# Semaphore wait thresholds across all five engine programs: the helper that skipped non-positive waits is removed, and the count functions clamp at zero

A Trainium2 kernel in raw Bass, reviewed for correctness before it was run.

## The reference

~~~python
import numpy as np
import jax
import jax.numpy as jnp
def _softmax(x, axis=-1):
    return jax.nn.softmax(x, axis=axis)
def _gelu(x):
    return jax.nn.gelu(x, approximate=True)
def _silu(x):
    return jax.nn.silu(x)
def _sigmoid(x):
    return jax.nn.sigmoid(x)
def _layernorm(x, axis=-1, eps=1e-05):
    m = jnp.mean(x, axis=axis, keepdims=True)
    v = jnp.var(x, axis=axis, keepdims=True)
    return (x - m) / jnp.sqrt(v + eps)
def _scatter_add(tgt, idx, src, axis=0):
    return tgt.at[idx].add(src)
def _segment_sum(src, seg, n):
    return jax.ops.segment_sum(src, seg, n)
kernel_name = 'mk_adj_resnorm_d1_adj_r2_a34b3f'
def setup_inputs(seed: int=0):
    np.random.seed(seed)
    _w = jnp.asarray
    def _rec_inputs():
        import jax
        import jax.numpy as jnp
        _gk = jax.random.key(seed)
        x = -0.000929 + 1 * jax.random.normal(jax.random.fold_in(_gk, 1), (8, 1024, 128), jnp.float32)
        _a = jax.random.bernoulli(jax.random.fold_in(_gk, 2), 0.015625, (8, 1024, 1024))
        adj = _a.astype(jnp.int32)
        return (x, adj)
    x, adj = _rec_inputs()
    def _L0_gnn_setup():
        import jax, jax.numpy as jnp
        import numpy as np
        B, N, E, H = (2, 1024, 128, 4)
        DK = E // H
        key = jax.random.key(seed)
        ks = jax.random.split(key, 7)
        xav = lambda k, shape, fan_in, fan_out: jax.random.uniform(k, shape, minval=-1.0, maxval=1.0, dtype=jnp.float32) * np.sqrt(6.0 / (fan_in + fan_out))
        return {'node_embeddings': jax.random.normal(ks[0], (B, N, E), dtype=jnp.float32), 'adjacency_matrices': jax.random.randint(ks[1], (B, N, N), 0, 2, dtype=jnp.int32), 'Wq': xav(ks[2], (H, E, DK), E, DK), 'Wk': xav(ks[3], (H, E, DK), E, DK), 'Wv': xav(ks[4], (H, E, DK), E, DK), 'Wo': xav(ks[5], (E, E), E, E), 'bo': jnp.zeros((E,), dtype=jnp.float32)}
    _L0_gnn_all = _L0_gnn_setup()
    _L0_gnn_in = {k: v for k, v in _L0_gnn_all.items() if k in ('Wq', 'Wk', 'Wv', 'Wo', 'bo')}
    del _L0_gnn_all
    return {'x': x, 'adj': adj, 'L0_gnn_Wq': _L0_gnn_in['Wq'], 'L0_gnn_Wk': _L0_gnn_in['Wk'], 'L0_gnn_Wv': _L0_gnn_in['Wv'], 'L0_gnn_Wo': _L0_gnn_in['Wo'], 'L0_gnn_bo': _L0_gnn_in['bo']}
def reference(x, adj, L0_gnn_Wq, L0_gnn_Wk, L0_gnn_Wv, L0_gnn_Wo, L0_gnn_bo):
    import jax
    import jax.numpy as jnp
    def _L0_gnn_ref(node_embeddings, adjacency_matrices, Wq, Wk, Wv, Wo, bo):
        import jax, jax.numpy as jnp
        import numpy as np
        B, N, E, H = (2, 1024, 128, 4)
        DK = E // H
        Q = jnp.einsum('bnd,hde->bhne', node_embeddings, Wq)
        K = jnp.einsum('bnd,hde->bhne', node_embeddings, Wk)
        V = jnp.einsum('bnd,hde->bhne', node_embeddings, Wv)
        scale = 1.0 / np.sqrt(DK).astype(np.float32)
        scores = jnp.einsum('bhne,bhme->bhnm', Q, K) * scale
        mask = adjacency_matrices[:, None, :, :] > 0
        scores = jnp.where(mask, scores, -jnp.inf)
        attn = jax.nn.softmax(scores, axis=-1)
        heads = jnp.einsum('bhnm,bhme->bhne', attn, V)
        concat = heads.transpose(0, 2, 1, 3).reshape(node_embeddings.shape[0], node_embeddings.shape[1], E)
        return concat @ Wo.T + bo
    x = _layernorm(x + _L0_gnn_ref(x, adj, L0_gnn_Wq, L0_gnn_Wk, L0_gnn_Wv, L0_gnn_Wo, L0_gnn_bo), axis=-1)
    return x
_drawn_inputs = setup_inputs
def setup_inputs(seed=0):
    import zlib
    import numpy as np
    out = dict(_drawn_inputs(seed))
    spreads = {'L0_gnn_bo': (0.0, 0.1)}
    factors = {}
    for name, (base, spread) in spreads.items():
        noise = np.random.default_rng([zlib.crc32(name.encode()), seed]).standard_normal(out[name].shape)
        drawn = base * np.exp(spread * noise) if base else spread * noise
        out[name] = jnp.asarray(drawn.astype(out[name].dtype))
    for name, factor in factors.items():
        out[name] = (out[name] * factor).astype(out[name].dtype)
    return out
~~~

## The kernel before

This version passed the check below.

~~~python
from contextlib import ExitStack
import concourse.bass as bass
from concourse import mybir
F32 = mybir.dt.float32
F32R = mybir.dt.float32r
BF16 = mybir.dt.bfloat16
I32 = mybir.dt.int32
ALU = mybir.AluOpType
ACT = mybir.ActivationFunctionType
P = 128
MASKED = -1e30
LOWEST = -1e20
EPS = 1e-5
def build_kernel(nc, x, adj, wq, wk, wv, wo_t, bo, out):
    B, N, E = x.shape
    H = wq.shape[1] // 32
    DK = E // H
    SCALE = float(DK) ** -0.5
    HALF = 512
    STEPS = B * N // HALF
    NB = HALF // P
    MT = N // P
    TILES = MT * H
    RING = 2
    SHIFT_ROW = 3 * DK
    STACK_DMAS = 3 * H * 2
    assert (E, H, DK, N) == (128, 4, 32, 1024)
    x_blocks = x.rearrange("b (t p) e -> (b t) p e", p=P)
    adj_blocks = adj.rearrange("b (t p) m -> (b t) p m", p=P)
    x_steps = x.rearrange("b (t c p) e -> (b t) p c e", p=P, c=NB)
    out_steps = out.rearrange("b (t c p) e -> (b t) p c e", p=P, c=NB)
    x_graphs = x.rearrange("b (t p) e -> b p t e", p=P)
    def order(s):
        after = {j: [] for j in range(TILES)}
        if s < STEPS - 1:
            for i in range(NB * H):
                after[i * 26 // (NB * H)].append(("max", i // H, i % H))
            after[28].append(("shift",))
        if s % 2 == 0 and s < STEPS - 2:
            after[5].append(("x_t",))
            after[9].append(("q",))
            after[12].append(("k",))
            after[15].append(("v",))
        if s >= 1:
            after[3].append(("drain",))
            for c in range(NB):
                after[5 + 2 * c].append(("recip", c))
            after[21].append(("project",))
            after[26].append(("norm",))
        items = []
        for j in range(TILES):
            items.append(("scores", j))
            if j % H == H - 1:
                g = j // H - 1
                if g >= 0:
                    items.append(("values", s, g))
                elif s >= 1:
                    items.append(("values", s - 1, MT - 1))
            items += after[j]
        return items
    JOBS = ("max", "shift", "x_t", "q", "k", "v", "project")
    BEFORE = [("x_t",), ("q",), ("k",), ("v",)] + [("max", c, h) for c in range(NB) for h in range(H)] + [("shift",)]
    AFTER = [("values", STEPS - 1, MT - 1), ("drain",)] + [("recip", c) for c in range(NB)] + [("project",), ("norm",)]
    def jobs_in(items):
        return sum(i[0] in JOBS for i in items)
    first_job = {-1: 0, 0: jobs_in(BEFORE)}
    for s in range(STEPS):
        first_job[s + 1] = first_job[s] + jobs_in(order(s))
    LOOP = 3
    PER = first_job[6] - first_job[2]
    assert PER == first_job[10] - first_job[6] == first_job[14] - first_job[10] and PER % 2 == 0
    shift_dram = nc.dram_tensor("shift_dram", (H * NB, P), F32, kind="Internal").ap()
    with ExitStack() as ctx:
        def sb(name, shape, dt):
            return ctx.enter_context(nc.sbuf_tensor(name, shape, dt))
        def sem(name):
            return ctx.enter_context(nc.semaphore(name))
        ident = sb("ident", [P, P], F32)
        ident_bf = sb("ident_bf", [P, P], BF16)
        ones = sb("ones", [P, DK], F32)
        wq_sb = sb("wq_sb", [P, P], F32)
        wk_sb = sb("wk_sb", [P, P], F32)
        wv_sb = sb("wv_sb", [P, P], F32)
        wo_sb = sb("wo_sb", [P, P], F32)
        bo_sb = sb("bo_sb", [P, NB, E], F32)
        minus_half = sb("minus_half", [P, NB], F32)
        adj_in = sb("adj_in", [P, NB, N], I32)
        mask = sb("mask", [P, 4, NB, N], BF16)
        x_in = sb("x_in", [P, MT, E], F32)
        x_t = sb("x_t", [P, N], F32)
        q_hi = sb("q_hi", [P, N], F32R)
        q_lo = sb("q_lo", [P, N], F32R)
        k_hi = sb("k_hi", [P, N], F32R)
        k_lo = sb("k_lo", [P, N], F32R)
        q_stack = [sb(f"q_stack{i}", [SHIFT_ROW + 1, 2, H, HALF], F32R) for i in range(2)]
        k_stack = [sb(f"k_stack{i}", [SHIFT_ROW + 1, H, N], F32R) for i in range(2)]
        values = [sb(f"values{i}", [P, MT, P], F32) for i in range(2)]
        masked_scores = sb("masked_scores", [P, 2, N], BF16)
        row_max = sb("row_max", [P, H, NB], F32)
        shift_t = sb("shift_t", [H * NB, P], F32R)
        probs = sb("probs", [P, RING, H, HALF], F32)
        heads_sum = sb("heads_sum", [P, HALF], F32)
        denoms = sb("denoms", [P, HALF], F32)
        recips = sb("recips", [P, HALF], F32)
        concat = sb("concat", [P, HALF], F32)
        x_res = sb("x_res", [P, NB, E], F32)
        res_bias = sb("res_bias", [P, NB, E], F32)
        y = sb("y", [P, NB, E], F32)
        stats = sb("stats", [P, NB, 6], F32)
        moments = sb("moments", [P, NB, 2], F32)
        var_eps = sb("var_eps", [P, NB], F32)
        rstd = sb("rstd", [P, NB], F32)
        y_norm = sb("y_norm", [P, 2, NB, E], F32)
        job = [ctx.enter_context(nc.psum_tensor(f"job{i}", [P, N], F32)) for i in range(2)]
        scores = [ctx.enter_context(nc.psum_tensor(f"scores{i}", [P, HALF], F32)) for i in range(2)]
        heads_acc = ctx.enter_context(nc.psum_tensor("heads_acc", [P, HALF], F32))
        denom_acc = ctx.enter_context(nc.psum_tensor("denom_acc", [P, HALF], F32))
        weights_loaded = sem("weights_loaded")
        x_loaded = sem("x_loaded")
        res_loaded = sem("res_loaded")
        adj_loaded = [sem(f"adj_loaded{i}") for i in range(NB)]
        stacks_loaded = sem("stacks_loaded")
        shift_out = sem("shift_out")
        shift_loaded = sem("shift_loaded")
        stored = [sem(f"stored{i}") for i in range(2)]
        fills = sem("fills")
        consts = sem("consts")
        masks_made = sem("masks_made")
        job_full = [sem(f"job_full{i}") for i in range(2)]
        job_free = [sem(f"job_free{i}") for i in range(2)]
        scores_ready = sem("scores_ready")
        probs_ready = sem("probs_ready")
        values_done = sem("values_done")
        x_t_ready = sem("x_t_ready")
        hi_ready = sem("hi_ready")
        v_ready = sem("v_ready")
        lo_ready = sem("lo_ready")
        shift_t_ready = sem("shift_t_ready")
        drained = sem("drained")
        recips_ready = sem("recips_ready")
        res_bias_ready = sem("res_bias_ready")
        concat_ready = sem("concat_ready")
        stats_ready = sem("stats_ready")
        moments_ready = sem("moments_ready")
        var_ready = sem("var_ready")
        rstd_ready = sem("rstd_ready")
        norm_ready = sem("norm_ready")
        waited = sem("waited")
        block = ctx.enter_context(nc.Block())
        def count(turn, s, per, more=0):
            n = per * s + more
            return n if isinstance(turn, int) else turn * (4 * per) + n
        def graphs(turn, s, per, more=0):
            n = per * (s // 2) + more
            return n if isinstance(turn, int) else turn * (2 * per) + n
        def wait(eng, semaphore, value):
            if not isinstance(value, int) or value > 0:
                eng.wait_ge(semaphore, value)
        def settle(eng, turn):
            if not isinstance(turn, int):
                eng.sem_inc(waited, 1)
        def uses(turn, n):
            return n // 2 if isinstance(turn, int) else turn * (PER // 2) + n // 2
        def run(eng, part):
            def items(turn, s, listed):
                n = first_job[s]
                for item in listed:
                    part(turn, s, item, n)
                    n += item[0] in JOBS
            items(0, -1, BEFORE)
            for s in range(2):
                items(0, s, order(s))
            with eng.Fori(0, LOOP) as turn:
                for s in range(2, 6):
                    items(turn, s, order(s))
            for s in range(4 * LOOP + 2, STEPS):
                items(0, s, order(s))
            items(0, STEPS, AFTER)
        @block.sync
        def _(sp):
            def load_adj(step, c, before, masks):
                wait(sp, masks_made, masks)
                sp.dma_start(adj_in[:, c, :], before).then_inc(adj_loaded[c], 16)
            sp.dma_start(x_in[:], x_graphs[0]).then_inc(x_loaded, 16)
            sp.dma_start(wq_sb[:], wq).then_inc(weights_loaded, 16)
            sp.dma_start(wk_sb[:], wk).then_inc(weights_loaded, 16)
            for c in range(NB):
                sp.dma_start(adj_in[:, c, :], adj_blocks[c]).then_inc(adj_loaded[c], 16)
            sp.dma_start(wv_sb[:], wv).then_inc(weights_loaded, 16)
            sp.dma_start(wo_sb[:], wo_t).then_inc(weights_loaded, 16)
            for c in range(NB):
                sp.dma_start(bo_sb[:, c, :], bo.partition_broadcast(P)).then_inc(weights_loaded, 16)
            def stacks(turn, s, which):
                hi, lo = (q_hi, q_lo) if which == "q" else (k_hi, k_lo)
                par = ((s + 2) // 2) % 2
                wait(sp, lo_ready, graphs(turn, s + 2, 2, 1 if which == "q" else 2))
                settle(sp, turn)
                if s >= 1:
                    wait(sp, scores_ready, count(turn, s, TILES))
                    settle(sp, turn)
                for row, part in enumerate((hi, lo, hi) if which == "q" else (hi, hi, lo)):
                    for h in range(H):
                        src = part[DK * h:DK * h + DK, :].bitcast(F32)
                        if which == "q":
                            dst = q_stack[par][DK * row:DK * row + DK, :, h, :].bitcast(F32)
                            src = src.rearrange("p (t n) -> p t n", t=2)
                        else:
                            dst = k_stack[par][DK * row:DK * row + DK, h, :].bitcast(F32)
                        sp.dma_start(dst, src).then_inc(stacks_loaded, 16)
            def part(turn, s, item, n):
                if item == ("scores", 0) and s % 2 == 0 and s < STEPS - 2:
                    wait(sp, x_t_ready, graphs(turn, s + 2, 1))
                    settle(sp, turn)
                    sp.dma_start(x_in[:], x_graphs[graphs(turn, s + 2, 1)]).then_inc(x_loaded, 16)
                if item[0] in "qk":
                    stacks(turn, s if s >= 0 else -2, item[0])
                if item[0] == "v" and s == -1:
                    more_adj(turn, -1)
                if item == ("scores", 0) and s < STEPS - 2:
                    more_adj(turn, s)
                if item[0] == "shift":
                    wait(sp, shift_t_ready, count(turn, s + 1, 1, 1))
                    settle(sp, turn)
                    sp.dma_start(shift_dram, shift_t[:].bitcast(F32)).then_inc(shift_out, 16)
                    wait(sp, shift_out, count(turn, s + 1, 16, 16))
                    settle(sp, turn)
                    dst = q_stack[((s + 1) // 2) % 2][SHIFT_ROW:SHIFT_ROW + 1, (s + 1) % 2, :, :]
                    sp.dma_start(dst.bitcast(F32).rearrange("p h n -> p (h n)"),
                                 shift_dram.rearrange("(o r) n -> o (r n)", o=1)).then_inc(shift_loaded, 16)
                if item == ("scores", 2):
                    wait(sp, res_bias_ready, count(turn, s, 1))
                    settle(sp, turn)
                    sp.dma_start(x_res[:], x_steps[count(turn, s, 1)]).then_inc(res_loaded, 16)
                if item[0] == "norm":
                    wait(sp, norm_ready, count(turn, s, NB))
                    k = (s - 1) % 2
                    settle(sp, turn)
                    sp.dma_start(out_steps[count(turn, s, 1, -1)], y_norm[:, k]).then_inc(stored[k], 16)
            def more_adj(turn, s):
                for c in range(NB):
                    wait(sp, masks_made, count(turn, s, NB, NB + c + 1))
                    settle(sp, turn)
                    sp.dma_start(adj_in[:, c, :], adj_blocks[count(turn, s, NB, 2 * NB + c)]).then_inc(adj_loaded[c], 16)
            run(sp, part)
            for k in range(2):
                sp.wait_ge(stored[k], 16 * STEPS // 2)
        @block.gpsimd
        def _(pool):
            for k, t in enumerate((ident, ident_bf)):
                nc.gpsimd.memset(t[:], 0.0).then_inc(consts, 1)
                pool.wait_ge(consts, 2 * k + 1)
                nc.gpsimd.affine_select(out=t[:], in_=t[:], compare_op=ALU.not_equal, fill=1.0, base=0,
                                        pattern=[[-1, P]], channel_multiplier=1).then_inc(consts, 1)
            def make_mask(turn, s, c):
                wait(pool, adj_loaded[c], count(turn, s, 16, 16))
                if s >= 4:
                    wait(pool, scores_ready, count(turn, s - 3, TILES))
                settle(pool, turn)
                nc.gpsimd.tensor_scalar(mask[:, s % 4, c, :], adj_in[:, c, :], 0, MASKED,
                                        ALU.is_le, ALU.mult).then_inc(masks_made, 1)
            def part(turn, s, item, n):
                if s == -1:
                    if item[0] == "x_t":
                        for c in range(NB):
                            make_mask(turn, 0, c)
                    return
                if s == 0 and item == ("scores", 0):
                    for c in range(NB):
                        make_mask(turn, 1, c)
                if item[0] == "scores" and item[1] in (2, 11, 17, 23) and s < STEPS - 2:
                    make_mask(turn, s + 2, (2, 11, 17, 23).index(item[1]))
                if item[0] == "drain":
                    wait(pool, res_loaded, count(turn, s, 16))
                    pool.wait_ge(weights_loaded, 16 * 8)
                    wait(pool, moments_ready, count(turn, s - 1, NB))
                    nc.gpsimd.tensor_tensor(res_bias[:], x_res[:], bo_sb[:], ALU.add).then_inc(res_bias_ready, 1)
                if item == ("recip", NB - 1):
                    wait(pool, recips_ready, count(turn, s, NB))
                    wait(pool, drained, count(turn, s, 2))
                    nc.gpsimd.tensor_tensor(concat[:], heads_sum[:], recips[:], ALU.mult).then_inc(concat_ready, 1)
                if item[0] == "norm":
                    wait(pool, moments_ready, count(turn, s, NB))
                    if s > 1:
                        wait(pool, norm_ready, count(turn, s - 1, NB))
                    settle(pool, turn)
                    nc.gpsimd.tensor_scalar(var_eps[:], moments[:, :, 1], EPS, None, ALU.add).then_inc(var_ready, 1)
                    wait(pool, var_ready, count(turn, s, 1))
                    pool.wait_ge(fills, 4)
                    nc.gpsimd.tensor_tensor(rstd[:], var_eps[:], minus_half[:], ALU.pow).then_inc(rstd_ready, 1)
            run(pool, part)
        @block.tensor
        def _(pe):
            pe.wait_ge(fills, 4)
            pe.wait_ge(consts, 4)
            pe.wait_ge(weights_loaded, 16 * 8)
            def part(turn, s, item, n):
                kind = item[0]
                if kind == "scores":
                    mt, h = item[1] // H, item[1] % H
                    par, half = (s // 2) % 2, s % 2
                    t = item[1]
                    if t == 0:
                        wait(pe, shift_loaded, count(turn, s, 16, 16))
                    wait(pe, probs_ready, count(turn, s, TILES, t - 1))
                    bank = scores[t % 2]
                    nc.tensor.matmul(bank[:], k_stack[par][:, h, mt * P:mt * P + P], q_stack[par][:, half, h, :],
                                     start=True, stop=False, skip_group_check=True)
                    for c in range(NB):
                        last = nc.tensor.matmul(bank[:, c * P:c * P + P], mask[:, s % 4, c, mt * P:mt * P + P],
                                                ident_bf[:], start=False, stop=(c == NB - 1), skip_group_check=True)
                    last.then_inc(scores_ready, 1)
                if kind == "values":
                    at, g = item[1], item[2]
                    d = at - s
                    wait(pe, probs_ready, count(turn, s, TILES, d * TILES + H * (g + 1)))
                    if g == 0:
                        wait(pe, drained, count(turn, s, 2))
                        wait(pe, v_ready, graphs(turn, s - s % 2, 1, 1))
                    for h in range(H):
                        nc.tensor.matmul(heads_acc[DK * h:DK * h + DK, :],
                                         values[(at // 2) % 2][:, g, DK * h:DK * h + DK], probs[:, g % RING, h, :],
                                         start=(g == 0), stop=(g == MT - 1))
                    for h in range(H):
                        last = nc.tensor.matmul(denom_acc[DK * h:DK * h + DK, :], ones[:], probs[:, g % RING, h, :],
                                                start=(g == 0), stop=(g == MT - 1))
                    last.then_inc(values_done, 1)
                if kind not in JOBS:
                    return
                slot = n % 2
                wait(pe, job_free[slot], uses(turn, n))
                if kind == "max":
                    c, h = item[1:]
                    nxt = s + 1
                    if (c, h) == (0, 0) and nxt % 2 == 0:
                        wait(pe, stacks_loaded, graphs(turn, nxt, 16 * STACK_DMAS, 16 * STACK_DMAS))
                    q_t, k_t = q_stack[(nxt // 2) % 2], k_stack[(nxt // 2) % 2]
                    for i in range(2):
                        last = nc.tensor.matmul(job[slot][:, i * HALF:i * HALF + HALF],
                                                q_t[0:SHIFT_ROW, nxt % 2, h, c * P:c * P + P],
                                                k_t[0:SHIFT_ROW, h, i * HALF:i * HALF + HALF], start=True, stop=True)
                elif kind == "shift":
                    wait(pe, job_free[1 - slot], uses(turn, n + 1))
                    last = nc.tensor.transpose(job[slot][0:H * NB, 0:P], row_max[:], ident[:])
                elif kind == "x_t":
                    wait(pe, x_loaded, graphs(turn, s + 2 if s >= 0 else 0, 16, 16))
                    for t in range(MT):
                        last = nc.tensor.transpose(job[slot][:, t * P:t * P + P], x_in[:, t, :], ident[:])
                elif kind in "qk":
                    if kind == "q":
                        wait(pe, x_t_ready, graphs(turn, s + 2 if s >= 0 else 0, 1, 1))
                    for i in range(2):
                        last = nc.tensor.matmul(job[slot][:, i * HALF:i * HALF + HALF], (wq_sb if kind == "q" else wk_sb)[:],
                                                x_t[:, i * HALF:i * HALF + HALF], start=True, stop=True)
                elif kind == "v":
                    for t in range(MT):
                        last = nc.tensor.matmul(job[slot][:, t * P:t * P + P], x_t[:, t * P:t * P + P], wv_sb[:],
                                                start=True, stop=True)
                elif kind == "project":
                    wait(pe, concat_ready, count(turn, s, 1))
                    for c in range(NB):
                        last = nc.tensor.matmul(job[slot][:, c * E:c * E + E], concat[:, c * P:c * P + P], wo_sb[:],
                                                start=True, stop=True)
                last.then_inc(job_full[slot], 1)
            run(pe, part)
        @block.scalar
        def _(act):
            def part(turn, s, item, n):
                kind, slot = item[0], n % 2
                if kind == "scores":
                    t = item[1]
                    wait(act, scores_ready, count(turn, s, TILES, t + 1))
                    if t % H == 0:
                        wait(act, values_done, count(turn, s, MT, t // H - RING + 1))
                    nc.scalar.activation(probs[:, (t // H) % RING, t % H, :], scores[t % 2][:], ACT.Exp,
                                         scale=SCALE).then_inc(probs_ready, 1)
                if kind == "drain":
                    wait(act, values_done, count(turn, s, MT))
                    wait(act, concat_ready, count(turn, s, 1, -1))
                    nc.scalar.copy(heads_sum[:], heads_acc[:]).then_inc(drained, 1)
                    nc.scalar.copy(denoms[:], denom_acc[:]).then_inc(drained, 1)
                if kind in ("shift", "x_t", "q", "k", "v"):
                    wait(act, job_full[slot], uses(turn, n + 2))
                if kind == "shift":
                    wait(act, shift_loaded, count(turn, s + 1, 16))
                    nc.scalar.mul(shift_t[:], job[slot][0:H * NB, 0:P], -1.0).then_inc(shift_t_ready, 1)
                if kind == "x_t":
                    nc.scalar.copy(x_t[:], job[slot][:]).then_inc(x_t_ready, 1)
                if kind in "qk":
                    wait(act, stacks_loaded, graphs(turn, s + 2 if s >= 0 else 0, 16 * STACK_DMAS))
                    nc.scalar.copy((q_hi if kind == "q" else k_hi)[:], job[slot][:]).then_inc(hi_ready, 1)
                if kind == "v":
                    if s >= 2:
                        wait(act, values_done, count(turn, s, MT))
                    g = (s + 2) // 2 if s >= 0 else 0
                    nc.scalar.copy(values[g % 2][:].rearrange("p t e -> p (t e)"), job[slot][:]).then_inc(v_ready, 1)
                if kind in ("shift", "x_t", "v"):
                    ready, per = {"shift": (shift_t_ready, count(turn, s + 1, 1, 1)),
                                  "x_t": (x_t_ready, graphs(turn, s + 2 if s >= 0 else 0, 1, 1)),
                                  "v": (v_ready, graphs(turn, s + 2 if s >= 0 else 0, 1, 1))}[kind]
                    wait(act, ready, per)
                    act.sem_inc(job_free[slot], 1)
            run(act, part)
        @block.vector
        def _(dve):
            nc.vector.memset(ones[:], 1.0).then_inc(fills, 1)
            nc.vector.memset(minus_half[:], -0.5).then_inc(fills, 1)
            for i in range(2):
                nc.vector.memset(k_stack[i][SHIFT_ROW:SHIFT_ROW + 1].bitcast(F32), 1.0).then_inc(fills, 1)
            def part(turn, s, item, n):
                kind, slot = item[0], n % 2
                if kind in ("max", "project"):
                    wait(dve, job_full[slot], uses(turn, n + 2))
                if kind == "max":
                    c, h = item[1:]
                    wait(dve, masks_made, count(turn, s + 1, NB, c + 1))
                    settle(dve, turn)
                    nc.vector.tensor_tensor_reduce(out=masked_scores[:, slot, :], in0=job[slot][:],
                                                   in1=mask[:, (s + 1) % 4, c, :], scale=1.0, scalar=LOWEST,
                                                   op0=ALU.add, op1=ALU.max,
                                                   accum_out=row_max[:, h, c:c + 1]).then_inc(job_free[slot], 1)
                if kind in "qk":
                    g_hi = graphs(turn, s + 2 if s >= 0 else 0, 2, 1 if kind == "q" else 2)
                    wait(dve, hi_ready, g_hi)
                    hi, lo = (q_hi, q_lo) if kind == "q" else (k_hi, k_lo)
                    nc.vector.tensor_tensor(lo[:], job[slot][:], hi[:].bitcast(F32), ALU.subtract).then_inc(lo_ready, 1)
                    wait(dve, lo_ready, g_hi)
                    dve.sem_inc(job_free[slot], 1)
                if kind == "recip":
                    c = item[1]
                    wait(dve, drained, count(turn, s, 2))
                    if c == 0:
                        wait(dve, concat_ready, count(turn, s, 1, -1))
                    nc.vector.reciprocal(recips[:, c * P:c * P + P], denoms[:, c * P:c * P + P]).then_inc(recips_ready, 1)
                if kind == "project":
                    wait(dve, res_bias_ready, count(turn, s, 1))
                    nc.vector.tensor_tensor(y[:], job[slot][:, 0:NB * E].rearrange("p (c e) -> p c e", c=NB),
                                            res_bias[:], ALU.add).then_inc(job_free[slot], 1)
                    wait(dve, job_free[slot], uses(turn, n + 2))
                    for c in range(NB):
                        nc.vector.bn_stats(stats[:, c, :], y[:, c, :]).then_inc(stats_ready, 1)
                    for c in range(NB):
                        wait(dve, stats_ready, count(turn, s - 1, NB, c + 1))
                        settle(dve, turn)
                        nc.vector.bn_aggr(moments[:, c, :], stats[:, c, :]).then_inc(moments_ready, 1)
                if kind == "norm":
                    wait(dve, rstd_ready, count(turn, s, 1))
                    if s > 2:
                        wait(dve, stored[(s - 1) % 2], stores(turn, s))
                    for c in range(NB):
                        nc.vector.tensor_scalar(y_norm[:, (s - 1) % 2, c, :], y[:, c, :], moments[:, c, 0:1],
                                                rstd[:, c:c + 1], ALU.subtract, ALU.mult).then_inc(norm_ready, 1)
            def stores(turn, s):
                n = 16 * ((s - 1) // 2)
                return n if isinstance(turn, int) else turn * 32 + n
            run(dve, part)
def kernel(x, adj, L0_gnn_Wq, L0_gnn_Wk, L0_gnn_Wv, L0_gnn_Wo, L0_gnn_bo):
    import numpy as np
    import concourse.bacc as bacc
    from concourse.bass_utils import run_bass_kernel_spmd
    def heads_last(w):
        return np.ascontiguousarray(np.transpose(np.asarray(w), (1, 0, 2)).reshape(w.shape[1], -1))
    arrays = {
        "x": np.ascontiguousarray(x),
        "adj": np.ascontiguousarray(adj),
        "wq": heads_last(L0_gnn_Wq),
        "wk": heads_last(L0_gnn_Wk),
        "wv": heads_last(L0_gnn_Wv),
        "wo_t": np.ascontiguousarray(np.asarray(L0_gnn_Wo).T),
        "bo": np.ascontiguousarray(L0_gnn_bo),
    }
    nc = bacc.Bacc("TRN2", target_bir_lowering=False, num_devices=1)
    args = [nc.dram_tensor(name, a.shape, mybir.dt.from_np(a.dtype), kind="ExternalInput").ap()
            for name, a in arrays.items()]
    out = nc.dram_tensor("out", x.shape, F32, kind="ExternalOutput").ap()
    build_kernel(nc, *args, out)
    r = run_bass_kernel_spmd(nc, [arrays], core_ids=[0])
    return r.results[0]["out"]
~~~

## The change

The change simplifies how the hand-synchronised attention kernel emits its semaphore waits. `count` and `graphs` now clamp the Python part of every threshold at zero, so each engine can call `wait_ge` directly and the filtering helper `wait` disappears. A first-trip wait that used to be left out becomes a wait for zero, which is met at once. The dataflow, the buffers and the loop over steps stay as they were.

~~~diff
--- before.py
+++ after.py
@@ -147,16 +147,13 @@
         norm_ready = sem("norm_ready")
         waited = sem("waited")
         block = ctx.enter_context(nc.Block())
         def count(turn, s, per, more=0):
-            n = per * s + more
+            n = max(per * s + more, 0)
             return n if isinstance(turn, int) else turn * (4 * per) + n
         def graphs(turn, s, per, more=0):
-            n = per * (s // 2) + more
+            n = max(per * (s // 2) + more, 0)
             return n if isinstance(turn, int) else turn * (2 * per) + n
-        def wait(eng, semaphore, value):
-            if not isinstance(value, int) or value > 0:
-                eng.wait_ge(semaphore, value)
         def settle(eng, turn):
             if not isinstance(turn, int):
                 eng.sem_inc(waited, 1)
         def uses(turn, n):
@@ -178,9 +175,9 @@
             items(0, STEPS, AFTER)
         @block.sync
         def _(sp):
             def load_adj(step, c, before, masks):
-                wait(sp, masks_made, masks)
+                sp.wait_ge(masks_made, masks)
                 sp.dma_start(adj_in[:, c, :], before).then_inc(adj_loaded[c], 16)
             sp.dma_start(x_in[:], x_graphs[0]).then_inc(x_loaded, 16)
             sp.dma_start(wq_sb[:], wq).then_inc(weights_loaded, 16)
             sp.dma_start(wk_sb[:], wk).then_inc(weights_loaded, 16)
@@ -192,12 +189,12 @@
                 sp.dma_start(bo_sb[:, c, :], bo.partition_broadcast(P)).then_inc(weights_loaded, 16)
             def stacks(turn, s, which):
                 hi, lo = (q_hi, q_lo) if which == "q" else (k_hi, k_lo)
                 par = ((s + 2) // 2) % 2
-                wait(sp, lo_ready, graphs(turn, s + 2, 2, 1 if which == "q" else 2))
+                sp.wait_ge(lo_ready, graphs(turn, s + 2, 2, 1 if which == "q" else 2))
                 settle(sp, turn)
                 if s >= 1:
-                    wait(sp, scores_ready, count(turn, s, TILES))
+                    sp.wait_ge(scores_ready, count(turn, s, TILES))
                     settle(sp, turn)
                 for row, part in enumerate((hi, lo, hi) if which == "q" else (hi, hi, lo)):
                     for h in range(H):
                         src = part[DK * h:DK * h + DK, :].bitcast(F32)
@@ -208,9 +205,9 @@
                             dst = k_stack[par][DK * row:DK * row + DK, h, :].bitcast(F32)
                         sp.dma_start(dst, src).then_inc(stacks_loaded, 16)
             def part(turn, s, item, n):
                 if item == ("scores", 0) and s % 2 == 0 and s < STEPS - 2:
-                    wait(sp, x_t_ready, graphs(turn, s + 2, 1))
+                    sp.wait_ge(x_t_ready, graphs(turn, s + 2, 1))
                     settle(sp, turn)
                     sp.dma_start(x_in[:], x_graphs[graphs(turn, s + 2, 1)]).then_inc(x_loaded, 16)
                 if item[0] in "qk":
                     stacks(turn, s if s >= 0 else -2, item[0])
@@ -218,28 +215,28 @@
                     more_adj(turn, -1)
                 if item == ("scores", 0) and s < STEPS - 2:
                     more_adj(turn, s)
                 if item[0] == "shift":
-                    wait(sp, shift_t_ready, count(turn, s + 1, 1, 1))
+                    sp.wait_ge(shift_t_ready, count(turn, s + 1, 1, 1))
                     settle(sp, turn)
                     sp.dma_start(shift_dram, shift_t[:].bitcast(F32)).then_inc(shift_out, 16)
-                    wait(sp, shift_out, count(turn, s + 1, 16, 16))
+                    sp.wait_ge(shift_out, count(turn, s + 1, 16, 16))
                     settle(sp, turn)
                     dst = q_stack[((s + 1) // 2) % 2][SHIFT_ROW:SHIFT_ROW + 1, (s + 1) % 2, :, :]
                     sp.dma_start(dst.bitcast(F32).rearrange("p h n -> p (h n)"),
                                  shift_dram.rearrange("(o r) n -> o (r n)", o=1)).then_inc(shift_loaded, 16)
                 if item == ("scores", 2):
-                    wait(sp, res_bias_ready, count(turn, s, 1))
+                    sp.wait_ge(res_bias_ready, count(turn, s, 1))
                     settle(sp, turn)
                     sp.dma_start(x_res[:], x_steps[count(turn, s, 1)]).then_inc(res_loaded, 16)
                 if item[0] == "norm":
-                    wait(sp, norm_ready, count(turn, s, NB))
+                    sp.wait_ge(norm_ready, count(turn, s, NB))
                     k = (s - 1) % 2
                     settle(sp, turn)
                     sp.dma_start(out_steps[count(turn, s, 1, -1)], y_norm[:, k]).then_inc(stored[k], 16)
             def more_adj(turn, s):
                 for c in range(NB):
-                    wait(sp, masks_made, count(turn, s, NB, NB + c + 1))
+                    sp.wait_ge(masks_made, count(turn, s, NB, NB + c + 1))
                     settle(sp, turn)
                     sp.dma_start(adj_in[:, c, :], adj_blocks[count(turn, s, NB, 2 * NB + c)]).then_inc(adj_loaded[c], 16)
             run(sp, part)
             for k in range(2):
@@ -251,11 +248,11 @@
                 pool.wait_ge(consts, 2 * k + 1)
                 nc.gpsimd.affine_select(out=t[:], in_=t[:], compare_op=ALU.not_equal, fill=1.0, base=0,
                                         pattern=[[-1, P]], channel_multiplier=1).then_inc(consts, 1)
             def make_mask(turn, s, c):
-                wait(pool, adj_loaded[c], count(turn, s, 16, 16))
+                pool.wait_ge(adj_loaded[c], count(turn, s, 16, 16))
                 if s >= 4:
-                    wait(pool, scores_ready, count(turn, s - 3, TILES))
+                    pool.wait_ge(scores_ready, count(turn, s - 3, TILES))
                 settle(pool, turn)
                 nc.gpsimd.tensor_scalar(mask[:, s % 4, c, :], adj_in[:, c, :], 0, MASKED,
                                         ALU.is_le, ALU.mult).then_inc(masks_made, 1)
             def part(turn, s, item, n):
@@ -269,23 +266,23 @@
                         make_mask(turn, 1, c)
                 if item[0] == "scores" and item[1] in (2, 11, 17, 23) and s < STEPS - 2:
                     make_mask(turn, s + 2, (2, 11, 17, 23).index(item[1]))
                 if item[0] == "drain":
-                    wait(pool, res_loaded, count(turn, s, 16))
+                    pool.wait_ge(res_loaded, count(turn, s, 16))
                     pool.wait_ge(weights_loaded, 16 * 8)
-                    wait(pool, moments_ready, count(turn, s - 1, NB))
+                    pool.wait_ge(moments_ready, count(turn, s - 1, NB))
                     nc.gpsimd.tensor_tensor(res_bias[:], x_res[:], bo_sb[:], ALU.add).then_inc(res_bias_ready, 1)
                 if item == ("recip", NB - 1):
-                    wait(pool, recips_ready, count(turn, s, NB))
-                    wait(pool, drained, count(turn, s, 2))
+                    pool.wait_ge(recips_ready, count(turn, s, NB))
+                    pool.wait_ge(drained, count(turn, s, 2))
                     nc.gpsimd.tensor_tensor(concat[:], heads_sum[:], recips[:], ALU.mult).then_inc(concat_ready, 1)
                 if item[0] == "norm":
-                    wait(pool, moments_ready, count(turn, s, NB))
+                    pool.wait_ge(moments_ready, count(turn, s, NB))
                     if s > 1:
-                        wait(pool, norm_ready, count(turn, s - 1, NB))
+                        pool.wait_ge(norm_ready, count(turn, s - 1, NB))
                     settle(pool, turn)
                     nc.gpsimd.tensor_scalar(var_eps[:], moments[:, :, 1], EPS, None, ALU.add).then_inc(var_ready, 1)
-                    wait(pool, var_ready, count(turn, s, 1))
+                    pool.wait_ge(var_ready, count(turn, s, 1))
                     pool.wait_ge(fills, 4)
                     nc.gpsimd.tensor_tensor(rstd[:], var_eps[:], minus_half[:], ALU.pow).then_inc(rstd_ready, 1)
             run(pool, part)
         @block.tensor
@@ -299,10 +296,10 @@
                     mt, h = item[1] // H, item[1] % H
                     par, half = (s // 2) % 2, s % 2
                     t = item[1]
                     if t == 0:
-                        wait(pe, shift_loaded, count(turn, s, 16, 16))
-                    wait(pe, probs_ready, count(turn, s, TILES, t - 1))
+                        pe.wait_ge(shift_loaded, count(turn, s, 16, 16))
+                    pe.wait_ge(probs_ready, count(turn, s, TILES, t - 1))
                     bank = scores[t % 2]
                     nc.tensor.matmul(bank[:], k_stack[par][:, h, mt * P:mt * P + P], q_stack[par][:, half, h, :],
                                      start=True, stop=False, skip_group_check=True)
                     for c in range(NB):
@@ -311,12 +308,12 @@
                     last.then_inc(scores_ready, 1)
                 if kind == "values":
                     at, g = item[1], item[2]
                     d = at - s
-                    wait(pe, probs_ready, count(turn, s, TILES, d * TILES + H * (g + 1)))
+                    pe.wait_ge(probs_ready, count(turn, s, TILES, d * TILES + H * (g + 1)))
                     if g == 0:
-                        wait(pe, drained, count(turn, s, 2))
-                        wait(pe, v_ready, graphs(turn, s - s % 2, 1, 1))
+                        pe.wait_ge(drained, count(turn, s, 2))
+                        pe.wait_ge(v_ready, graphs(turn, s - s % 2, 1, 1))
                     for h in range(H):
                         nc.tensor.matmul(heads_acc[DK * h:DK * h + DK, :],
                                          values[(at // 2) % 2][:, g, DK * h:DK * h + DK], probs[:, g % RING, h, :],
                                          start=(g == 0), stop=(g == MT - 1))
@@ -326,38 +323,38 @@
                     last.then_inc(values_done, 1)
                 if kind not in JOBS:
                     return
                 slot = n % 2
-                wait(pe, job_free[slot], uses(turn, n))
+                pe.wait_ge(job_free[slot], uses(turn, n))
                 if kind == "max":
                     c, h = item[1:]
                     nxt = s + 1
                     if (c, h) == (0, 0) and nxt % 2 == 0:
-                        wait(pe, stacks_loaded, graphs(turn, nxt, 16 * STACK_DMAS, 16 * STACK_DMAS))
+                        pe.wait_ge(stacks_loaded, graphs(turn, nxt, 16 * STACK_DMAS, 16 * STACK_DMAS))
                     q_t, k_t = q_stack[(nxt // 2) % 2], k_stack[(nxt // 2) % 2]
                     for i in range(2):
                         last = nc.tensor.matmul(job[slot][:, i * HALF:i * HALF + HALF],
                                                 q_t[0:SHIFT_ROW, nxt % 2, h, c * P:c * P + P],
                                                 k_t[0:SHIFT_ROW, h, i * HALF:i * HALF + HALF], start=True, stop=True)
                 elif kind == "shift":
-                    wait(pe, job_free[1 - slot], uses(turn, n + 1))
+                    pe.wait_ge(job_free[1 - slot], uses(turn, n + 1))
                     last = nc.tensor.transpose(job[slot][0:H * NB, 0:P], row_max[:], ident[:])
                 elif kind == "x_t":
-                    wait(pe, x_loaded, graphs(turn, s + 2 if s >= 0 else 0, 16, 16))
+                    pe.wait_ge(x_loaded, graphs(turn, s + 2 if s >= 0 else 0, 16, 16))
                     for t in range(MT):
                         last = nc.tensor.transpose(job[slot][:, t * P:t * P + P], x_in[:, t, :], ident[:])
                 elif kind in "qk":
                     if kind == "q":
-                        wait(pe, x_t_ready, graphs(turn, s + 2 if s >= 0 else 0, 1, 1))
+                        pe.wait_ge(x_t_ready, graphs(turn, s + 2 if s >= 0 else 0, 1, 1))
                     for i in range(2):
                         last = nc.tensor.matmul(job[slot][:, i * HALF:i * HALF + HALF], (wq_sb if kind == "q" else wk_sb)[:],
                                                 x_t[:, i * HALF:i * HALF + HALF], start=True, stop=True)
                 elif kind == "v":
                     for t in range(MT):
                         last = nc.tensor.matmul(job[slot][:, t * P:t * P + P], x_t[:, t * P:t * P + P], wv_sb[:],
                                                 start=True, stop=True)
                 elif kind == "project":
-                    wait(pe, concat_ready, count(turn, s, 1))
+                    pe.wait_ge(concat_ready, count(turn, s, 1))
                     for c in range(NB):
                         last = nc.tensor.matmul(job[slot][:, c * E:c * E + E], concat[:, c * P:c * P + P], wo_sb[:],
                                                 start=True, stop=True)
                 last.then_inc(job_full[slot], 1)
@@ -367,38 +364,38 @@
             def part(turn, s, item, n):
                 kind, slot = item[0], n % 2
                 if kind == "scores":
                     t = item[1]
-                    wait(act, scores_ready, count(turn, s, TILES, t + 1))
+                    act.wait_ge(scores_ready, count(turn, s, TILES, t + 1))
                     if t % H == 0:
-                        wait(act, values_done, count(turn, s, MT, t // H - RING + 1))
+                        act.wait_ge(values_done, count(turn, s, MT, t // H - RING + 1))
                     nc.scalar.activation(probs[:, (t // H) % RING, t % H, :], scores[t % 2][:], ACT.Exp,
                                          scale=SCALE).then_inc(probs_ready, 1)
                 if kind == "drain":
-                    wait(act, values_done, count(turn, s, MT))
-                    wait(act, concat_ready, count(turn, s, 1, -1))
+                    act.wait_ge(values_done, count(turn, s, MT))
+                    act.wait_ge(concat_ready, count(turn, s, 1, -1))
                     nc.scalar.copy(heads_sum[:], heads_acc[:]).then_inc(drained, 1)
                     nc.scalar.copy(denoms[:], denom_acc[:]).then_inc(drained, 1)
                 if kind in ("shift", "x_t", "q", "k", "v"):
-                    wait(act, job_full[slot], uses(turn, n + 2))
+                    act.wait_ge(job_full[slot], uses(turn, n + 2))
                 if kind == "shift":
-                    wait(act, shift_loaded, count(turn, s + 1, 16))
+                    act.wait_ge(shift_loaded, count(turn, s + 1, 16))
                     nc.scalar.mul(shift_t[:], job[slot][0:H * NB, 0:P], -1.0).then_inc(shift_t_ready, 1)
                 if kind == "x_t":
                     nc.scalar.copy(x_t[:], job[slot][:]).then_inc(x_t_ready, 1)
                 if kind in "qk":
-                    wait(act, stacks_loaded, graphs(turn, s + 2 if s >= 0 else 0, 16 * STACK_DMAS))
+                    act.wait_ge(stacks_loaded, graphs(turn, s + 2 if s >= 0 else 0, 16 * STACK_DMAS))
                     nc.scalar.copy((q_hi if kind == "q" else k_hi)[:], job[slot][:]).then_inc(hi_ready, 1)
                 if kind == "v":
                     if s >= 2:
-                        wait(act, values_done, count(turn, s, MT))
+                        act.wait_ge(values_done, count(turn, s, MT))
                     g = (s + 2) // 2 if s >= 0 else 0
                     nc.scalar.copy(values[g % 2][:].rearrange("p t e -> p (t e)"), job[slot][:]).then_inc(v_ready, 1)
                 if kind in ("shift", "x_t", "v"):
                     ready, per = {"shift": (shift_t_ready, count(turn, s + 1, 1, 1)),
                                   "x_t": (x_t_ready, graphs(turn, s + 2 if s >= 0 else 0, 1, 1)),
                                   "v": (v_ready, graphs(turn, s + 2 if s >= 0 else 0, 1, 1))}[kind]
-                    wait(act, ready, per)
+                    act.wait_ge(ready, per)
                     act.sem_inc(job_free[slot], 1)
             run(act, part)
         @block.vector
         def _(dve):
@@ -408,45 +405,45 @@
                 nc.vector.memset(k_stack[i][SHIFT_ROW:SHIFT_ROW + 1].bitcast(F32), 1.0).then_inc(fills, 1)
             def part(turn, s, item, n):
                 kind, slot = item[0], n % 2
                 if kind in ("max", "project"):
-                    wait(dve, job_full[slot], uses(turn, n + 2))
+                    dve.wait_ge(job_full[slot], uses(turn, n + 2))
                 if kind == "max":
                     c, h = item[1:]
-                    wait(dve, masks_made, count(turn, s + 1, NB, c + 1))
+                    dve.wait_ge(masks_made, count(turn, s + 1, NB, c + 1))
                     settle(dve, turn)
                     nc.vector.tensor_tensor_reduce(out=masked_scores[:, slot, :], in0=job[slot][:],
                                                    in1=mask[:, (s + 1) % 4, c, :], scale=1.0, scalar=LOWEST,
                                                    op0=ALU.add, op1=ALU.max,
                                                    accum_out=row_max[:, h, c:c + 1]).then_inc(job_free[slot], 1)
                 if kind in "qk":
                     g_hi = graphs(turn, s + 2 if s >= 0 else 0, 2, 1 if kind == "q" else 2)
-                    wait(dve, hi_ready, g_hi)
+                    dve.wait_ge(hi_ready, g_hi)
                     hi, lo = (q_hi, q_lo) if kind == "q" else (k_hi, k_lo)
                     nc.vector.tensor_tensor(lo[:], job[slot][:], hi[:].bitcast(F32), ALU.subtract).then_inc(lo_ready, 1)
-                    wait(dve, lo_ready, g_hi)
+                    dve.wait_ge(lo_ready, g_hi)
                     dve.sem_inc(job_free[slot], 1)
                 if kind == "recip":
                     c = item[1]
-                    wait(dve, drained, count(turn, s, 2))
+                    dve.wait_ge(drained, count(turn, s, 2))
                     if c == 0:
-                        wait(dve, concat_ready, count(turn, s, 1, -1))
+                        dve.wait_ge(concat_ready, count(turn, s, 1, -1))
                     nc.vector.reciprocal(recips[:, c * P:c * P + P], denoms[:, c * P:c * P + P]).then_inc(recips_ready, 1)
                 if kind == "project":
-                    wait(dve, res_bias_ready, count(turn, s, 1))
+                    dve.wait_ge(res_bias_ready, count(turn, s, 1))
                     nc.vector.tensor_tensor(y[:], job[slot][:, 0:NB * E].rearrange("p (c e) -> p c e", c=NB),
                                             res_bias[:], ALU.add).then_inc(job_free[slot], 1)
-                    wait(dve, job_free[slot], uses(turn, n + 2))
+                    dve.wait_ge(job_free[slot], uses(turn, n + 2))
                     for c in range(NB):
                         nc.vector.bn_stats(stats[:, c, :], y[:, c, :]).then_inc(stats_ready, 1)
                     for c in range(NB):
-                        wait(dve, stats_ready, count(turn, s - 1, NB, c + 1))
+                        dve.wait_ge(stats_ready, count(turn, s - 1, NB, c + 1))
                         settle(dve, turn)
                         nc.vector.bn_aggr(moments[:, c, :], stats[:, c, :]).then_inc(moments_ready, 1)
                 if kind == "norm":
-                    wait(dve, rstd_ready, count(turn, s, 1))
+                    dve.wait_ge(rstd_ready, count(turn, s, 1))
                     if s > 2:
-                        wait(dve, stored[(s - 1) % 2], stores(turn, s))
+                        dve.wait_ge(stored[(s - 1) % 2], stores(turn, s))
                     for c in range(NB):
                         nc.vector.tensor_scalar(y_norm[:, (s - 1) % 2, c, :], y[:, c, :], moments[:, c, 0:1],
                                                 rstd[:, c:c + 1], ALU.subtract, ALU.mult).then_inc(norm_ready, 1)
             def stores(turn, s):
~~~

## The check

The check is the build for the chip, then a run in the instruction-level simulator with its race detector on. The run must end, and the outputs must be finite and agree with the reference within bounds. The ways it can end:

A. it passes
B. a data race: two accesses to the same memory (SBUF, PSUM or DRAM) that nothing orders, a PSUM bank conflict among them
C. a semaphore race: a wait that different increments can meet, or an increment or clear that is not ordered with a wait and can change what the wait sees
D. deadlock or hang: instructions wait on each other for ever, whether the build finds the cycle, the simulator stops, or the run times out
E. NaN or inf turns up in an output or on the way
F. wrong values: finite, but they differ from the reference by more than the check allows
G. a read of memory that was never written or still holds another tile's data, or an access out of bounds
H. the build refuses the kernel: no space, an operand or instruction that the hardware rules do not allow, or a check of the builder such as low-precision accumulation
I. the chip stops the program with an error

## The review, before the run

The diff touches no operand, shape, buffer or increment. It can break the kernel in four ways: a threshold that changes, a zero wait that misbehaves, a call to the removed helper that was left behind, or a clamped value used as an index.

**Thresholds inside the loop.** `Fori(0, LOOP)` runs s = 2..5 with a symbolic `turn`, and the clamp acts on the Python part before `turn * (4 * per)` is added. A negative part here would shift every trip.
- `count(turn, s, MT, t // H - RING + 1)` is at least 16 - 1 = 15.
- `count(turn, s, TILES, t - 1)` is at least 63.
- `count(turn, s, TILES, d * TILES + H * (g + 1))` with d = -1 and g = 7 is 32s.
- `count(turn, s - 3, TILES)` is reached with s = 4..7, so it is at least 32.
- `count(turn, s - 1, NB, c + 1)` is at least 5.
- `count(turn, s, 1, -1)` is at least 1.

None is negative, so `max` changes nothing in the loop. The old helper always emitted the wait for a non-integer value, so the loop's waits are identical.

**Thresholds outside the loop.** Two waits had negative values, both at s = 0. PE's `probs_ready` at t = 0 was -1, and ACT's `values_done` at t = 0 was 0 - 2 + 1 = -1. Both become 0 through `count`. `uses` has no clamp, but its n starts at 0. `stores` is called only under `if s > 2`, so it is at least 16. No negative threshold reaches `wait_ge`.

**New zero waits, all in unrolled code:**
- PE: `probs_ready` at s = 0, t = 0 and 1; `drained` at s = 0, g = 0; `job_free` for jobs 0 and 1.
- ACT: `values_done` at s = 0, t = 0 and 4; `shift_loaded` for the first shift; `stacks_loaded` for the first q and k; `concat_ready` at the s = 1 drain.
- DVE: `concat_ready` at s = 1, c = 0.
- Pool: `moments_ready` at the s = 1 drain.
- SP: `res_bias_ready` at s = 0.

A semaphore that starts at 0 and only rises meets `>= 0` at once, so no new blocking edge and no cycle appears. No previous order is lost, because those waits were absent before.

**Semaphore races.** The least trusted place is `act.wait_ge(stacks_loaded, graphs(..., 16 * STACK_DMAS))` for the first k. Its threshold is 0 while the twelve q stack DMAs may be in flight.

The next graph has the same pattern: the threshold is 384 while that graph's q DMAs add up to 192 more. That form passed in the version before. A wait for zero needs no particular increment. It also need not protect anything, since no earlier stack DMA reads `k_hi`.

The first waits on `job_free` happen before any matching job has been produced, so they are ordinary too.

**Builder.** A zero immediate is an ordinary threshold: a plain double-use loop written as `wait_ge(dma_sem, i*32)` has it on its first trip. Each instruction that a zero wait precedes already carries a positive constant wait in the tail steps, s = 14 and 15. `settle` does nothing for an integer `turn`, before and after. A builder that refuses zero is the remaining doubt.

**Leftover calls.** Every `wait(sp|pool|pe|act|dve, ...)` in the old text has a converted line, the unused `load_adj` included, so no NameError arises. `max` is not shadowed; apart from its own calls, `ALU.max` and the name `row_max`, "max" occurs only as a string.

**Indices from `count` and `graphs`.** `out_steps[count(turn, s, 1, -1)]` starts at 0 for s = 1. `adj_blocks[count(turn, s, NB, 2 * NB + c)]` with s = -1 gives 4 + c. `x_graphs[graphs(turn, s + 2, 1)]` starts at 1. None is clamped, so every DMA addresses the same block as before.

**Buffers, PSUM and numerics.** The guards on `job`, `scores`, `heads_acc`, `mask`, `probs`, the stacks and `y_norm` keep their positive thresholds. The q/k hi-lo split, masked max, exp, reciprocal and layernorm are untouched, so values, NaN behaviour and written bytes stay the same.

Chances: A 0.92, B 0.01, C 0.025, D 0.01, E 0.003, F 0.005, G 0.005, H 0.02, I 0.002.

Forecast: A

## The result

The version passed the check.

## Why

The diff changes thresholds and wait sites only. No `then_inc`, operand or shape moves, so it can fail in four ways: a changed number, a wait that was absent before, a leftover call to `wait`, or a clamped index.

**Loop thresholds.** The clamp acts on the Python part, and `return n if isinstance(turn, int) else turn * (4 * per) + n` adds the trip afterwards. The loop covers `range(2, 6)`, so every Python part is already positive. The smallest is `count(turn, s, 1, -1)`, which is 1 at s = 2. Another with a negative term is `act.wait_ge(values_done, count(turn, s, MT, t // H - RING + 1))`, which is 16 - 1 = 15 at s = 2, t = 0. The old helper never dropped a symbolic value, so the loop's waits are unchanged.

That start at s = 2 matters. Suppose the loop had begun at s = 0, with its later trips keeping the item order that `order` gives for s >= 1. On its second trip this wait would become 32 instead of 31.

In PE's code order, `scores` 2 comes before `scores` 3, and only after `scores` 3 comes the previous step's last `values`, which makes the 32nd increment. `scores` 2 waits for the exp of tile 0. That exp would wait for `values_done` at 32, which PE has not reached. That is a deadlock. This variant was not run.

**Step 0 thresholds.** Two old values were negative: `probs_ready` at t = 0 (0 + 0 - 1) and `values_done` at t = 0 (0 - 2 + 1). Both become 0. A clamp at 1 would have hung the first `q` copy, whose `stacks_loaded` wait would need a DMA that itself waits for `lo_ready` from that copy. It would also have hung the first tile: PE would wait for an exp before it wrote the scores, and ACT's first exp waits for `scores_ready` at 1. This was not run either.

**Added waits.** Counting through the unrolled code gives fourteen zero waits:
- `probs_ready`, `values_done`, `job_free`, `stacks_loaded` and `concat_ready`, two each;
- `drained`, `shift_loaded`, `moments_ready` and `res_bias_ready`, one each.

A semaphore that never falls below 0 meets `>= 0` at once, so none can block. None is needed for order either, since the version before passed without them.

**The first `k` copy.** `act.wait_ge(stacks_loaded, graphs(..., 16 * STACK_DMAS))` is a wait for 0 while twelve `q` stack DMAs may be in flight. It depends on none of them. `k_hi` has no earlier reader.

For the next graph the threshold is 16 × 24 = 384. ACT already met that number at the `q` copy, before the new `q` DMAs could add to the semaphore. So the sum cannot be filled by the wrong DMAs.

**Names and indices.** Every `wait(` call on the five engines is converted, including the one in the unused `load_adj`. The counts used as indices stay non-negative without the clamp:
- `out_steps` starts at 0 for s = 1;
- `x_steps` starts at 0 for s = 0;
- `adj_blocks` starts at 4 for s = -1;
- `x_graphs` starts at 1 for s = 0 and reaches 4 + 3 = 7 on the last trip.

The pass of this version settles that the builder and the race detector accept these zero waits. It does not show whether the builder keeps such a wait as an instruction or drops it, nor what it costs.

## On a chip

No run on a chip is shown. From the code alone, a wait for zero should be met at once whatever the semaphore holds, so the added waits can cost issue time but not order. Nothing shown measures that cost, and the kernel's other dependencies rest on the simulator's race detector alone.

## The review in hindsight

The forecast was right. Two steps decided it: working out that every Python part inside the loop is already positive, so that "the loop's waits are identical", and listing the zero waits that the unrolled code gains. The list is complete.

One supporting sentence is wrong: "Each instruction that a zero wait precedes already carries a positive constant wait in the tail steps, s = 14 and 15." The condition `if s % 2 == 0 and s < STEPS - 2` schedules no `x_t`, `q`, `k` or `v` at 14 or 15. The constant positive form of the `stacks_loaded` wait stands at s = 0, where `graphs(0, 2, 384)` gives 384. The conclusion survives with that step put in its place.

The remark that the next graph's `k` wait "passed in the version before" leans on a run where code order gives the reason: ACT has already waited for the same 384 at `q`.

## What to carry to other kernels

When a clamp is put into a function that computes semaphore thresholds, evaluate its argument at the first step of every unrolled part and at the first step of the loop body. A clamp applied before the trip term is added leaves the loop's thresholds as they were only if the loop's constant part is never negative; otherwise it raises the threshold on every later trip. For each wait that newly appears, check that its value is zero. Where the same function also yields DMA indices, check that the clamp never acts there.
